# A change to a kernel

A Trainium2 kernel in raw Bass for eight cores. Each change is traced through the code before it is run; then its result is given, and at the end why.

## The inputs

From the reference program:

~~~python
kernel_name = 'mk_early_fusion_embed_d1_tok_img768_r4_5ec75c'
~~~

The reference program's inputs, by name, type and shape, before any split over the cores:

~~~text
x: float32 [32, 3, 96, 96]
x_txt: int32 [32, 128]
mask_BS_i1_0: int32 [32, 128]
L0_tok_gamma: float32 [3840]
L0_tok_beta: float32 [3840]
L0_tok_W: float32 [3840, 192]
L0_tok_b: float32 [192]
L0_txt_emb_word: float32 [8000, 192]
L0_txt_emb_pos: float32 [1024, 192]
L0_txt_emb_ln_s: float32 [192]
L0_txt_emb_ln_b: float32 [192]
L0_txt_Wq: float32 [4, 192, 192]
L0_txt_bq: float32 [4, 192]
L0_txt_Wk: float32 [4, 192, 192]
L0_txt_bk: float32 [4, 192]
L0_txt_Wv: float32 [4, 192, 192]
L0_txt_bv: float32 [4, 192]
L0_txt_Wo: float32 [4, 192, 192]
L0_txt_bo: float32 [4, 192]
L0_txt_ln1_s: float32 [4, 192]
L0_txt_ln1_b: float32 [4, 192]
L0_txt_W1: float32 [4, 192, 768]
L0_txt_b1: float32 [4, 768]
L0_txt_W2: float32 [4, 768, 192]
L0_txt_b2: float32 [4, 192]
L0_txt_ln2_s: float32 [4, 192]
L0_txt_ln2_b: float32 [4, 192]
L0_attn_Wi: float32 [192, 384]
L0_attn_bi: float32 [384]
L0_attn_Wconv: float32 [192, 4]
L0_attn_bconv: float32 [192]
L0_attn_Wdt: float32 [192, 192]
L0_attn_bdt: float32 [192]
L0_attn_WB: float32 [192, 3072]
L0_attn_bB: float32 [3072]
L0_attn_WC: float32 [192, 3072]
L0_attn_bC: float32 [3072]
L0_attn_A_log: float32 [192, 16]
L0_attn_D: float32 [192]
L0_attn_Wo: float32 [192, 192]
L0_attn_bo: float32 [192]
L0_ffn_slot_params: float32 [192, 8, 4]
L0_ffn_scale: float32 []
L0_ffn_W_down: float32 [8, 192, 24]
L0_ffn_b_down: float32 [8, 24]
L0_ffn_W_up: float32 [8, 24, 192]
L0_ffn_b_up: float32 [8, 192]
~~~

## The kernel

This version passes the check below. Parts that the changes do not touch are left out, as marked.

~~~python
from contextlib import ExitStack
import numpy as np
import concourse.bass as bass
from concourse import mybir
ALU = mybir.AluOpType
ACT = mybir.ActivationFunctionType
AX = mybir.AxisListType
F32 = mybir.dt.float32
BF16 = mybir.dt.bfloat16
F16 = mybir.dt.float16
I32 = mybir.dt.int32
P = 128
D = 192
D1 = D - P
NCORES = 8
B_ALL = 32
B = B_ALL // NCORES
S = 128
N_IMG = 36
T = N_IMG + S
L = 4
NH = 12
DH = D // NH
# ... lines 24 to 31 left out
NS = 16
KC = 4
W_SCALE = 64.0
Q_SCALE = DH ** -0.5 / W_SCALE
SLOTS = 32
NE = 8
NP_ = 4
# ... lines 39 to 47 stand in the diff
PASSES = ((0, 0, P), (1, 0, P), (0, 1, P), (2, 2, P), (3, 3, 97))
# ... lines 49 to 61 stand in the diff
        self.low_scale = sb("low_scale", [P, 1])
        self.b2_rows = sb("b2_rows", [P, 2, D])
# ... lines 64 to 67 left out
        self.attn_rows_loaded, self.ffn_rows_loaded = sem("attn_rows"), sem("ffn_rows")
        self.attn_high_done, self.attn_low_done = sem("attn_weights_high"), sem("attn_weights_low")
        self.ffn_high_done, self.ffn_low_done = sem("ffn_weights_high"), sem("ffn_weights_low")
    def load_attn(self, sp, l):
        w, raw = self.io["wqkv"][l], self.qkv_raw
        for dst, src in ((raw[:, 0], w[0:P]), (raw[0:D1, 1], w[P:D]), (raw[D1:P, 1], w[P:D]),
                         (raw[0:D1, 2], w[P:D]), (raw[D1:D1 + 1, 2], w[D:D + 1]), (raw[96:97, 2], w[D:D + 1])):
# ... lines 75 to 81 stand in the diff
    def load_ffn(self, sp, l):
        w, raw = self.io["w1"][l], self.w1_raw
        for dst, src in ((raw[:, 0], w[0:P]), (raw[0:D1, 1], w[P:D]), (raw[D1:P, 1], w[P:D]), (raw[0:D1, 2], w[P:D]),
                         (raw[D1:D1 + 1, 2], w[D:D + 1]), (raw[96:97, 2], w[D:D + 1]),
                         (self.w2_raw[:], self.io["w2"][l].rearrange("(c p) n -> p c n", p=P))):
            sp.dma_start(dst, src).then_inc(self.ffn_loaded, 16)
    def load_ffn_rows(self, sp, l):
        c = l % 2
        for dst, src in ((self.b2_rows[:, c], self.io["b2"][l].partition_broadcast(P)),
                         (self.ln2_s[:, c], self.io["ln2_s"][l].partition_broadcast(P)),
                         (self.ln2_b[:, c], self.io["ln2_b"][l].partition_broadcast(P))):
            sp.dma_start(dst, src).then_inc(self.ffn_rows_loaded, 16)
    def wait_attn_rows(self, engine, l):
        engine.wait_ge(self.attn_rows_loaded, 16 * self.N_ATTN_ROWS * (l + 1))
    def wait_ffn_rows(self, engine, l):
        engine.wait_ge(self.ffn_rows_loaded, 16 * self.N_FFN_ROWS * (l + 1))
    def attn_high(self, act, l):
# ... lines 99 to 102 left out
        scalar.mul(self.qkv_high3[:], self.qkv_raw[:, 2], self.low_scale[:, 0:1]).then_inc(self.attn_high_done, 1)
    def attn_low(self, dve, l):
        dve.wait_ge(self.attn_high_done, l + 1)
        vector = self.nc.vector
        w = self.qkv[:, l % 2]
        vector.scalar_tensor_tensor(w[:, 1], self.qkv_raw[:, 0], W_SCALE, w[:, 0], ALU.mult, ALU.subtract)
        vector.scalar_tensor_tensor(w[:, 3], self.qkv_raw[:, 2], W_SCALE, self.qkv_high3[:], ALU.mult, ALU.subtract).then_inc(self.attn_low_done, 1)
    def first_attn_low(self, pool):
        pool.wait_ge(self.attn_high_done, 1)
        w, raw, gpsimd = self.qkv[:, 0], self.qkv_raw, self.nc.gpsimd
        gpsimd.tensor_scalar(raw[:, 0:3:2], raw[:, 0:3:2], W_SCALE, None, ALU.mult).then_inc(self.attn_scaled, 1)
# ... lines 114 to 116 left out
    def ffn_high(self, act, l, part):
# ... lines 118 to 122 left out
        else:
            scalar.mul(self.w1_high3[:], self.w1_raw[:, 2], self.low_scale[:, 0:1])
            scalar.mul(self.w2[:, l % 2, 0], self.w2_raw[:], W_SCALE).then_inc(self.ffn_high_done, 1)
    def ffn_low(self, dve, l, part):
# ... lines 127 to 131 left out
        else:
            vector.scalar_tensor_tensor(w[:, 1], self.w1_raw[:, 0], W_SCALE, w[:, 0], ALU.mult, ALU.subtract)
            vector.scalar_tensor_tensor(w[:, 3], self.w1_raw[:, 2], W_SCALE, self.w1_high3[:], ALU.mult, ALU.subtract).then_inc(self.ffn_low_done, 1)
class SsmWeights:
    COLUMNS = NS * D // 4
    N_BUF = 2
    N_PIECES = 2 * NS * D // COLUMNS
    N_LOADS = 6
    def __init__(self, nc, sb, sem, io, low_scale):
# ... lines 141 to 147 stand in the diff
    def piece(self, i):
        name, w = (("wB", self.wB), ("wC", self.wC))[i // (self.N_PIECES // 2)]
        c = i % (self.N_PIECES // 2) * self.COLUMNS
        return name, w, slice(c, c + self.COLUMNS)
    def load(self, sp, i):
        name, _, at = self.piece(i)
        w, st = self.io[name][:, at], self.stage[:, i % self.N_BUF]
        if i >= self.N_BUF:
            sp.wait_ge(self.low_done, i - self.N_BUF + 1)
        for dst, src in ((st[:, 0], w[0:P]), (st[0:D1, 1], w[P:D]), (st[D1:P, 1], w[P:D]),
                         (st[0:D1, 2], w[P:D]), (st[D1:D1 + 1, 2], w[D:D + 1]), (st[96:97, 2], w[D:D + 1])):
            sp.dma_start(dst, src).then_inc(self.loaded[i % self.N_BUF], 16)
    def wait_loaded(self, engine, i):
        engine.wait_ge(self.loaded[i % self.N_BUF], 16 * self.N_LOADS * (i // self.N_BUF + 1))
    def make_high(self, act, i):
        _, w, at = self.piece(i)
        self.wait_loaded(act, i)
# ... lines 165 to 187 stand in the diff
def text_encoder(nc, io, sem, H, consts, weights, ssm_weights, small, key_bias, f_h, image_placed):
    ident, ident_bf, half, q_scale = (consts[k] for k in ("ident", "ident_bf", "half", "q_scale"))
    with ExitStack() as ctx:
        def sb(name, shape, dt=F32):
            return ctx.enter_context(nc.sbuf_tensor(name, shape, dt))
        def psum(name, shape, dt=F32):
            return ctx.enter_context(nc.psum_tensor(name, shape, dt))
# ... lines 195 to 202 stand in the diff
        rstd = sb("rstd", [P, 2])
        var_eps = sb("var_eps", [P, 2])
        h_b2 = sb("h_b2", [P, B, D])
        score = psum("txt_scores", [P, 4, 512])
        bank = [score[:, i] for i in range(4)] + [psum(f"txt_bank{i}", [P, 512]) for i in range(4, 8)]
# ... lines 208 to 211 left out
        shift = sb("shift", [P, 4, 3, S], BF16)
        probsT = sb("probsT", [P, 4, 3, S])
# ... lines 214 to 220 stand in the diff
        s_sc, s_max, s_shift, s_scT, s_exp = sem("scores_done"), sem("max_done"), sem("shift_done"), sem("scoresT_done"), sem("exp_done")
        s_q, s_kv = sem("q_done"), sem("kv_done")
        s_kh, s_qh = sem("k_high"), sem("q_high")
        s_qe, s_ke, s_qv = sem("q_copied"), sem("k_copied"), sem("q_valid_done")
        s_pv, s_rd, s_oTe = sem("pv_done"), sem("reciprocal_steps"), sem("oT_done")
        s_wo, s_xadd, s_st, s_stat = sem("wo_done"), sem("attn_added"), sem("attn_bn"), sem("attn_stats")
        s_h, s_pc, s_hb = sem("attn_h_written"), sem("attn_pool_steps"), sem("h_with_b2")
        s_ag, f_ag = sem("attn_aggr"), sem("ffn_aggr")
        f_1, f_g, f_2 = sem("ffn1_done"), sem("gelu_done"), sem("ffn2_done")
        f_c, f_st, f_stat = sem("ffn_added"), sem("ffn_bn"), sem("ffn_stats")
# ... lines 231 to 234 left out
        def attn_nth(g):
            return 2 * B * (g // B) + g % B
# ... lines 237 to 274 stand in the diff
            def _(pe):
                def x_transposed(n, u):
                    if n:
                        pe.wait_ge(s_xl, n)
                    nc.tensor.transpose(bank[7][:, 0:S], H[:, u, 0:P], ident[:])
                    nc.tensor.transpose(bank[7][0:D1, S:2 * S], H[:, u, P:D], ident[:]).then_inc(s_xT, 1)
                def attn_x_transposed(g):
                    l, u = divmod(g, B)
                    pe.wait_ge(f_h, g + 1 if l else B)
                    x_transposed(attn_nth(g), u)
                def ffn_x_transposed(w):
                    pe.wait_ge(s_h, w + 1)
                    x_transposed(ffn_nth(w), w % B)
                def project_q(g):
# ... lines 289 to 292 left out
                    if g:
                        pe.wait_ge(s_qe, g)
                        pe.wait_ge(s_xadd, g - u if u < 2 else g - 2)
                    if g and u == 0:
                        pe.wait_ge(f_g, 2 * (g - 2) + 2)
# ... lines 298 to 305 left out
                def project_kv(g):
# ... lines 307 to 309 left out
                    pe.wait_ge(s_xl, attn_nth(g) + 1)
                    pe.wait_ge(weights.attn_low_done, l + 1)
# ... lines 312 to 318 stand in the diff
                                             start=(k == 0), stop=(k == len(PASSES) - 1))
                    for k, (a, b, rows) in enumerate(PASSES):
                        last = nc.tensor.matmul(bank[5][:, 3 * S:4 * S], xT16[0:rows, par, b, :], w_qkv[0:rows, a, 6 * P:7 * P],
                                                start=(k == 0), stop=(k == len(PASSES) - 1))
                    last.then_inc(s_kv, 1)
                def scores(g):
                    u = g % B
                    pe.wait_ge(s_qe, g + 1)
# ... lines 327 to 338 stand in the diff
                                last = nc.tensor.matmul(bank[r][:, i * S:(i + 1) * S], q16[at, g % 2, i, :], k16[at, g % 2, 0, i, :],
                                                        start=False, stop=True, skip_group_check=True)
                        last.then_inc(s_sc, 1)
# ... lines 342 to 351 stand in the diff
                                last = nc.tensor.matmul(bank[r][:, i * S:(i + 1) * S], k16[at, g % 2, part, i, :], q_valid[at, g % 2, i, :],
                                                        start=False, stop=(part == 1), skip_group_check=True)
                    last.then_inc(s_scT, 1)
                def outputs(g):
                    u = g % B
                    pe.wait_ge(s_qh, g + 1)
                    if g:
# ... lines 359 to 376 stand in the diff
                    pe.wait_ge(s_oTe, g + 1)
                    pe.wait_ge(s_qe, min(g + 3, (l + 1) * B))
                    if g:
# ... lines 380 to 387 stand in the diff
                    pe.wait_ge(s_xl, ffn_nth(w) + 1)
                    if u == 0 and chunks[0] == 0:
                        pe.wait_ge(weights.ffn_low_done, l + 1)
# ... lines 391 to 396 stand in the diff
                        out = ffn1_banks(w)[c // 4][:, (c % 4) * S:(c % 4 + 1) * S]
                        for k, (a, b, rows) in enumerate(PASSES):
                            last = nc.tensor.matmul(out, w1[0:rows, a, c * P:(c + 1) * P], xT16[0:rows, w % 2, b, :],
                                                    start=(k == 0), stop=(k == len(PASSES) - 1))
                        if c in (3, NF - 1):
                            last.then_inc(f_1, 1)
# ... lines 403 to 410 stand in the diff
                        if c in (0, 4):
# ... lines 412 to 429 left out
                for l in range(L):
# ... lines 431 to 438 left out
                    for u in range(B):
# ... lines 440 to 452 left out
                        elif u + 1 < B:
                            ffn1(g, (0, 4))
                        else:
                            ffn1(g, (4, NF))
                            ffn1(g + 1)
                        if u + 3 < B:
                            attn_x_transposed(g + u + 3)
                        if u + 1 < B:
# ... lines 461 to 468 stand in the diff
                    if l + 1 < L:
                        attn_x_transposed(g + B)
                    ffn2(g + 2)
                    if l + 1 < L:
# ... lines 473 to 479 left out
            def _(act):
# ... lines 481 to 487 left out
                def x_high(n):
# ... lines 489 to 492 left out
                    nc.scalar.copy(xT16[0:D1, n % 2, 2:4, :],
                                   bank[7][0:D1, S:2 * S].unsqueeze(1).to_broadcast([D1, 2, S])).then_inc(s_xh, 1)
# ... lines 495 to 498 left out
                def high_kv(g):
# ... lines 500 to 504 left out
                    copy_v(g, bank[5], slice(0, 4)).then_inc(s_kh, 1)
                def high_qv(g):
# ... lines 507 to 510 left out
                    copy_v(g, bank[4], slice(4, 6)).then_inc(s_qh, 1)
                def probabilities(g, r0):
                    act.wait_ge(s_scT, 2 * g + r0 // 2 + 1)
                    if g:
                        act.wait_ge(s_pv, g)
                    nc.scalar.activation(probsT[:, r0:r0 + 2].rearrange("p r i s -> p r (i s)"), score[:, r0:r0 + 2, 0:3 * S],
                                         ACT.Exp).then_inc(s_exp, 1)
                def denominators(g):
# ... lines 519 to 527 stand in the diff
                    for k, (lo, hi) in enumerate(GELU_HALVES):
                        act.wait_ge(f_1, 2 * w + k + 1)
                        nc.scalar.activation(fT[:, w % 2, lo:hi], ffn1_banks(w)[k], ACT.Gelu, scale=1.0 / W_SCALE).then_inc(f_g, 1)
                        act.wait_ge(f_g, 2 * w + k + 1)
# ... lines 532 to 537 left out
                for l in range(L):
# ... lines 539 to 547 left out
                    for u in range(B - 1):
# ... lines 549 to 557 left out
                            x_high(attn_nth(g + u + 3))
# ... lines 559 to 566 stand in the diff
                    gelu(g)
                    x_high(ffn_nth(g + 2))
                    gelu(g + 1)
                    gelu(g + 2)
# ... lines 571 to 587 stand in the diff
                    dve.wait_ge(s_xh, n + 1)
                    nc.vector.tensor_tensor(xT16[:, n % 2, 1, :], bank[7][:, 0:S], xT16[:, n % 2, 0, :], ALU.subtract)
                    nc.vector.tensor_tensor(xT16[D1:P, n % 2, 2, :], bank[7][0:D1, S:2 * S], xT16[0:D1, n % 2, 3, :],
                                            ALU.subtract).then_inc(s_xl, 1)
                def low_k(g):
                    dve.wait_ge(s_kh, g + 1)
                    nc.vector.scalar_tensor_tensor(k16[:, g % 2, 1].rearrange("p t s -> p (t s)"), bank[5][:, 0:3 * S], 1.0 / W_SCALE,
# ... lines 595 to 602 left out
                def residual(g):
                    l, u = divmod(g, B)
                    dve.wait_ge(s_wo, g + 1)
                    if u >= 2:
                        dve.wait_ge(s_h, g - 1)
                    elif l:
                        dve.wait_ge(f_h, B + g - 1)
                    nc.vector.tensor_tensor(xres[:, u % 2, :], bank[4][:, 0:D], H[:, u, :], ALU.add).then_inc(s_xadd, 1)
# ... lines 611 to 618 left out
                def residual_stats(g):
# ... lines 620 to 622 left out
                    dve.wait_ge(s_xadd, g + 1)
                    centred(g % 2, g, s_st, s_ag, s_stat, weights.ln1_s[:, l % 2])
                def attention_norm(g):
# ... lines 626 to 628 left out
                    nc.vector.scalar_tensor_tensor(H[:, u, :], xres[:, g % 2, :], rstd[:, g % 2:g % 2 + 1], weights.ln1_b[:, l % 2],
                                                   ALU.mult, ALU.add).then_inc(s_h, 1)
                def ffn_norm(w):
# ... lines 632 to 635 left out
                    nc.vector.scalar_tensor_tensor(H[:, u, :], xres[:, w % 2, :], rstd[:, w % 2:w % 2 + 1], weights.ln2_b[:, l % 2],
                                                   ALU.mult, ALU.add).then_inc(f_h, 1)
                def negative_max(g, r0):
                    dve.wait_ge(s_sc, 2 * g + r0 // 2 + 1)
                    if g:
                        dve.wait_ge(s_shift, 4 * (g - 1) + r0 + 2)
                    nc.vector.tensor_reduce(neg_max[:, r0:r0 + 2, :], score[:, r0:r0 + 2, 0:3 * S].rearrange("p r (i s) -> p r i s", i=3),
                                            AX.X, ALU.max, negate=True).then_inc(s_max, 1)
                def normalise(g):
# ... lines 645 to 652 stand in the diff
                        nc.vector.tensor_tensor(fT16[:, w % 2, 1, lo:hi], fT[:, w % 2, lo:hi], fT16[:, w % 2, 0, lo:hi], ALU.subtract).then_inc(f_fl, 1)
                def ffn_residual(w):
# ... lines 655 to 658 left out
                    if u >= 2:
                        dve.wait_ge(f_h, B + w - 1)
                    else:
                        dve.wait_ge(s_h, w + 3)
                    nc.vector.scalar_tensor_tensor(xres[:, par, :], ffn2_out(w), 1.0 / W_SCALE, h_b2[:, u, :], ALU.mult, ALU.add).then_inc(f_c, 1)
                    dve.wait_ge(f_c, w + 1)
# ... lines 665 to 671 stand in the diff
                nc.vector.memset(ones_v[:], 1.0).then_inc(s_const, 1)
                dve.wait_ge(s_nk, 1)
                nc.vector.tensor_scalar(no_key[:], row_max[:], 0.5 * MASKED, None, ALU.is_le).then_inc(s_nk, 1)
                nc.vector.memset(ssm_weights.stage[:, :, 2], 0.0).then_inc(s_const, 1)
                dve.wait_ge(s_const, 2)
                nc.vector.memset(ones_v[:, DH:2 * DH], 0.0)
# ... lines 678 to 680 left out
                nc.vector.tensor_scalar(pad_row[:, 1:], no_keys[0:1], float(N_PAD), None, ALU.mult).then_inc(s_valid, 1)
# ... lines 682 to 689 left out
                for l in range(L):
# ... lines 691 to 702 left out
                    for u in range(B - 1):
# ... lines 704 to 716 left out
                        if u + 2 < B:
# ... lines 718 to 736 stand in the diff
                    gelu_low(g)
# ... lines 738 to 740 left out
                        small.setup_slots(dve)
# ... lines 742 to 747 stand in the diff
                    ffn_norm(g + 1)
                    if l + 1 < L:
# ... lines 750 to 757 left out
                    if l + 1 < L:
                        halves_q(g + B)
                        gelu_low(g + 3)
                        negative_max(g + B, 0)
# ... lines 762 to 767 stand in the diff
                def attention_rstd(g):
                    par = g % 2
                    pool.wait_ge(s_stat, g + 1)
                    if g % B >= 2:
                        pool.wait_ge(s_h, g - 1)
                    elif g >= B:
                        pool.wait_ge(f_h, B + g - 1)
                    nc.gpsimd.tensor_tensor(rstd[:, par:par + 1], var_eps[:, par:par + 1], half[:], ALU.pow).then_inc(s_pc, 1)
                def ffn_rstd(w):
                    par = w % 2
                    pool.wait_ge(f_stat, w + 1)
                    if w % B >= 2:
                        pool.wait_ge(f_h, B + w - 1)
                    else:
                        pool.wait_ge(s_h, w + 3)
                    nc.gpsimd.tensor_tensor(rstd[:, par:par + 1], var_eps[:, par:par + 1], half[:], ALU.pow).then_inc(f_pc, 1)
                def h_plus_b2(w):
# ... lines 785 to 787 left out
                    pool.wait_ge(s_h, w + 1)
                    nc.gpsimd.tensor_tensor(h_b2[:, u, :], H[:, u, :], weights.b2_rows[:, l % 2], ALU.add).then_inc(s_hb, 1)
                def shifts(g, r0):
                    pool.wait_ge(s_max, 2 * g + r0 // 2 + 1)
                    if g:
                        pool.wait_ge(s_scT, 2 * (g - 1) + r0 // 2 + 1)
                    for r in (r0, r0 + 1):
                        nc.gpsimd.tensor_tensor(shift[:, r], key_bias[:, g % B:g % B + 1, :].to_broadcast([P, 3, S]),
                                                neg_max[:, r].unsqueeze(2).to_broadcast([P, 3, S]), ALU.add).then_inc(s_shift, 1)
# ... lines 797 to 804 left out
                for l in range(L):
# ... lines 806 to 813 left out
                    for u in range(B - 1):
# ... lines 815 to 818 left out
                        if u + 2 < B:
# ... lines 820 to 827 stand in the diff
                    h_plus_b2(g + LAST)
                    for u in range(B - 1):
                        ffn_rstd(g + u)
                    if l + 1 < L:
# ... lines 832 to 834 left out
def text_layout(x):
    def with_bias(w, b):
        return np.concatenate([w, b[:, None, :]], axis=1)
    wq = with_bias(x["L0_txt_Wq"], x["L0_txt_bq"])
    wk = with_bias(x["L0_txt_Wk"], x["L0_txt_bk"])
    wv = with_bias(x["L0_txt_Wv"], x["L0_txt_bv"])
    wq_tiles = np.zeros((L, D + 1, 3 * P), np.float32)
    wk_tiles = np.zeros((L, D + 1, 3 * P), np.float32)
    for r in range(4):
        for i, h in enumerate(HEADS_OF_GROUP[r]):
# ... lines 845 to 855 stand in the diff
        emb_ln_s=x["L0_txt_emb_ln_s"], emb_ln_b=x["L0_txt_emb_ln_b"],
        wqkv=np.concatenate([wq_tiles, wk_tiles, wv], axis=2), wo=wo,
        w1=with_bias(x["L0_txt_W1"], x["L0_txt_b1"]), w2=x["L0_txt_W2"], b2=x["L0_txt_b2"],
# ... lines 859 to 866 left out
def patch_embedding(nc, io, sem, H, H_img, consts, weights, small, key_bias, f_h, s_back):
    ident, half, band, q_scale = consts["ident"], consts["half"], consts["band"], consts["q_scale"]
    R = TOK_ROWS
    with ExitStack() as ctx:
        def sb(name, shape, dt=F32):
            return ctx.enter_context(nc.sbuf_tensor(name, shape, dt, side="right"))
# ... lines 873 to 877 left out
        mult = sb("tok_mult", [P, WF])
# ... lines 879 to 914 left out
        with nc.Block() as block:
            @block.sync
            def _(sp):
# ... lines 918 to 944 left out
            def _(dve):
# ... lines 946 to 1026 left out
            def _(act):
# ... lines 1028 to 1046 left out
            def _(pool):
# ... lines 1048 to 1063 left out
            def _(pe):
# ... lines 1065 to 1097 left out
    mult = np.zeros((3, 18, 18), np.float32)
# ... lines 1099 to 1111 left out
        self.engine, self.semaphore, self.per, self.j, self.n = engine, semaphore, per, j, 0
# ... lines 1113 to 1116 left out
    def wait(self, n=None):
# ... lines 1118 to 1123 left out
        self.nc, self.io = nc, io
# ... lines 1125 to 1133 left out
        self.scale = sb("slot_scale", [P, 1])
# ... lines 1135 to 1140 left out
        io = self.io
        for dst, src in ((self.raw0[:], io["slot_params"][0:P]), (self.raw1[:], io["slot_params"][P:D]),
                         (self.scale[:], io["slot_scale"].partition_broadcast(P)), (self.a_log[:], io["a_log"])):
            sp.dma_start(dst, src).then_inc(self.l_s, 16)
    def load_late(self, sp):
        io = self.io
        for dst, src in ((self.wconv[:], io["wconv"]), (self.wi0[:], io["wi"][0:P]), (self.wi1[:], io["wi"][P:D + 1]),
                         (self.wdt0[:], io["wdt"][0:P]), (self.wdt1[:], io["wdt"][P:D + 1]),
                         (self.wso0[:], io["wso"][0:P]), (self.wso1[:], io["wso"][P:2 * P]), (self.bso[:], io["bso"][0].partition_broadcast(P)),
                         (self.wd0[:], io["wd"][0:P]), (self.wd1[:], io["wd"][P:D + 1]), (self.wu[:], io["wu"])):
# ... lines 1151 to 1183 left out
def ssm_and_slots(nc, io, sem, H, H_img, consts, ssm_weights, small):
# ... lines 1185 to 1188 left out
    with ExitStack() as ctx:
        def sb(name, shape, dt=F32):
            return ctx.enter_context(nc.sbuf_tensor(name, shape, dt))
# ... lines 1192 to 1194 left out
        with ExitStack() as tmp:
# ... lines 1196 to 1234 left out
            with nc.Block() as block:
                @block.tensor
                def _(pe):
                    def one_tile(tile, bank, w0, w1, c0, x0, x1, done):
                        at = slice(c0 + tile * P, c0 + (tile + 1) * P)
# ... lines 1240 to 1272 left out
                        one_tile(tile, pb[6 + tile], wdt0, wdt1, 0, uc[:, 0].rearrange("p s t -> p (s t)"), uc1[:], F["D"])
# ... lines 1274 to 1348 left out
                def _(act):
# ... lines 1350 to 1415 left out
                    def scan_steps(j, first, last_pair):
# ... lines 1417 to 1419 left out
                        for n in range(UNITS):
# ... lines 1421 to 1423 left out
                            nc.scalar.activation(decay[:, n % 2, :, 1:], dt[:, j, segment(n)].rearrange("p (s t) -> p s t", s=2)[:, :, 1:], ACT.Exp,
                                                 scale=a_neg[:, n:n + 1]).then_inc(s_a, 1)
# ... lines 1426 to 1443 left out
                def _(dve):
# ... lines 1445 to 1558 left out
                    def back_softmax(j):
# ... lines 1560 to 1573 left out
                        nc.vector.tensor_tensor(dexp[:, 1, :].rearrange("p (s t) -> p s t", s=2), dview,
                                                dmax[:, 2, :].unsqueeze(2).to_broadcast([SLOTS, 2, T]), ALU.mult).then_inc(K["cd"], 1)
# ... lines 1576 to 1610 left out
                    front_norm_a(0)
# ... lines 1612 to 1619 stand in the diff
                    front_skip(0)
# ... lines 1621 to 1624 left out
                    for piece in (back_yg, back_residual, back_statistics, back_norm, back_normalise, back_max, back_softmax, back_dtok):
                        piece(NPAIR - 1)
                @block.gpsimd
                def _(pool):
# ... lines 1629 to 1671 left out
def slot_experts(nc, io, sem, H, H_img, xt0, xt1, c_all, pb, small):
    with ExitStack() as ctx:
        def sb(name, shape, dt=F32):
            return ctx.enter_context(nc.sbuf_tensor(name, shape, dt))
# ... lines 1676 to 1686 left out
        with nc.Block() as block:
            @block.sync
            def _(sp):
# ... lines 1690 to 1695 left out
            def _(pe):
# ... lines 1697 to 1707 left out
                for b in range(B):
                    at = slice(SLOTS * b, SLOTS * (b + 1))
# ... lines 1710 to 1712 left out
            def _(act):
# ... lines 1714 to 1724 left out
            def _(dve):
# ... lines 1726 to 1739 left out
        return np.concatenate([w, b[None]], axis=0)
# ... lines 1741 to 1767 left out
def build(nc, io):
    with ExitStack() as ctx:
        def sb(name, shape, dt=F32):
            return ctx.enter_context(nc.sbuf_tensor(name, shape, dt))
        def sem(name):
            return ctx.enter_context(nc.semaphore(name))
# ... lines 1774 to 1776 left out
        ident_bf = sb("ident_bf", [P, P], BF16)
# ... lines 1778 to 1780 left out
        half = sb("half", [P, 1])
        consts = dict(ident=ident, ident_bf=ident_bf, ident_h=ident_h, band=band, band_f=band_f, half=half, q_scale=sb("q_scale", [P, 1]))
        key_bias = sb("key_bias", [P, B, S], BF16)
        f_h, image_placed = sem("layer_h_written"), sem("tok_rows_placed")
# ... lines 1785 to 1787 left out
        with ExitStack() as text_ctx:
# ... lines 1789 to 1792 left out
            ssm_weights = SsmWeights(nc, right_sb, sem, io, weights.low_scale)
# ... lines 1794 to 1796 left out
def kernel(**inputs):
# ... lines 1798 to 1805 left out
    io = {}
    shared = {name: np.ascontiguousarray(a) for name, a in shared.items()}
    for name, a in {**shared, **own[0]}.items():
        io[name] = nc.dram_tensor(f"in_{name}", a.shape, mybir.dt.from_np(a.dtype), kind="ExternalInput").ap()
    io["out"] = nc.dram_tensor("out_h", (B, T, D), F32, kind="ExternalOutput").ap()
# ... lines 1811 to 1814 left out
~~~

## The check

Each version is built for the chip and then run in the instruction-level simulator with its race detector on. The run must end, and the outputs must be finite and agree with the reference within bounds. A version can fail by a data race, a semaphore race, a deadlock, NaN or inf, wrong values, a read of memory that it has not written, or a refusal by the build. The simulator fills memory that was never written with NaN and refuses most reads of bytes that still belong to an earlier tile.

## Change 1, to the kernel above

~~~diff
--- before.py
+++ after.py
@@ -39,9 +39,6 @@
 HID = 24
 HEADS_OF_GROUP = [(2, 3, 8), (6, 7, 9), (0, 1, 10), (4, 5, 11)]
 ROW_GROUP = (1, 3, 0, 2)
-PAIR_TILES = ((1, 3, 4), (0, 2, 5))
-HALF_OF_GROUP = (0, 0, 1, 1)
-OD = 96
 def load_table(nc, table):
     nc.scalar.add_instruction(mybir.InstLoadActFuncSet(name=nc.get_next_instruction_name(), act_func_set_id=table, ins=[], outs=[]))
 QKV = 6 * P + D
@@ -49,13 +46,13 @@
 class TextWeights:
     N_ATTN = 6
     N_FFN = 7
-    N_ATTN_ROWS = 3
+    N_ATTN_ROWS = 4
     N_FFN_ROWS = 3
     def __init__(self, nc, sb, sem, io):
         self.nc, self.io = nc, io
         self.qkv_raw, self.qkv = sb("w_qkv_raw", [P, 3, QKV]), sb("w_qkv", [P, 2, 4, QKV], F16)
         self.qkv_high3 = sb("w_qkv_high3", [P, QKV], F16)
-        self.wo = sb("wo", [OD + 1, 2, 2, D])
+        self.wo0, self.wo1 = sb("wo0", [P, 2, D]), sb("wo1", [D1 + 1, 2, D])
         self.w1_raw, self.w2_raw = sb("w1_raw", [P, 3, FF]), sb("w2_raw", [P, NF, D])
         self.w1, self.w2 = sb("w1", [P, 2, 4, FF], F16), sb("w2", [P, 2, 2, NF, D], F16)
         self.w1_high3 = sb("w1_high3", [P, FF], F16)
@@ -75,7 +72,7 @@
             sp.dma_start(dst, src).then_inc(self.attn_loaded, 16)
     def load_attn_rows(self, sp, l):
         c = l % 2
-        for dst, src in ((self.wo[:, c], self.io["wo"][l]),
+        for dst, src in ((self.wo0[:, c], self.io["wo"][l, 0:P]), (self.wo1[:, c], self.io["wo"][l, P:D + 1]),
                          (self.ln1_s[:, c], self.io["ln1_s"][l].partition_broadcast(P)),
                          (self.ln1_b[:, c], self.io["ln1_b"][l].partition_broadcast(P))):
             sp.dma_start(dst, src).then_inc(self.attn_rows_loaded, 16)
@@ -141,7 +138,7 @@
         self.nc, self.io, self.low_scale = nc, io, low_scale
         self.wB, self.wC = (sb(n, [P, 4, NS * D], F16) for n in ("wB", "wC"))
         self.loaded = [sem(f"stage_loaded{i}") for i in range(self.N_BUF)]
-        self.high_done, self.slow_high_done, self.low_done = sem("ssm_weights_high"), sem("ssm_weights_high_pool"), sem("ssm_weights_low")
+        self.high_done, self.low_done = sem("ssm_weights_high"), sem("ssm_weights_low")
     def stage_buffers(self, sb):
         self.stage = sb("stage", [P, self.N_BUF, 3, self.COLUMNS])
         self.high = sb("high", [P, self.N_BUF, self.COLUMNS], F16)
@@ -165,23 +162,9 @@
         self.nc.scalar.mul(w[:, 0, at], self.stage[:, i % self.N_BUF, 0], W_SCALE)
         self.nc.scalar.mul(w[:, 2, at], self.stage[:, i % self.N_BUF, 1], W_SCALE)
         self.nc.scalar.mul(self.high[:, i % self.N_BUF], self.stage[:, i % self.N_BUF, 2], self.low_scale[:, 0:1]).then_inc(self.high_done, 1)
-    def make_high_slowly(self, pool, i, part):
-        _, w, at = self.piece(i)
-        self.wait_loaded(pool, i)
-        st, gpsimd = self.stage[:, i % self.N_BUF], self.nc.gpsimd
-        if part == 0:
-            gpsimd.tensor_scalar(w[:, 0, at], st[:, 0], W_SCALE, None, ALU.mult)
-        elif part == 1:
-            gpsimd.tensor_scalar(w[:, 2, at], st[:, 1], W_SCALE, None, ALU.mult)
-        else:
-            gpsimd.tensor_scalar(self.high[:, i % self.N_BUF], st[:, 2], self.low_scale[:, 0:1], None,
-                                 ALU.mult).then_inc(self.slow_high_done, 1)
     def make_low(self, dve, i):
         _, w, at = self.piece(i)
-        if i % 2 and i + 1 < self.N_PIECES:
-            dve.wait_ge(self.slow_high_done, i // 2 + 1)
-        else:
-            dve.wait_ge(self.high_done, (i + 1) // 2 + 1)
+        dve.wait_ge(self.high_done, i + 1)
         st, vector = self.stage[:, i % self.N_BUF], self.nc.vector
         vector.scalar_tensor_tensor(w[:, 1, at], st[:, 0], W_SCALE, w[:, 0, at], ALU.mult, ALU.subtract)
         vector.scalar_tensor_tensor(w[:, 3, at], st[:, 2], W_SCALE, self.high[:, i % self.N_BUF], ALU.mult, ALU.subtract).then_inc(self.low_done, 1)
@@ -195,8 +178,9 @@
         xT16 = sb("xT16", [P, 2, 4, S], F16)
         v_sb = sb("v_sb", [P, 2, NH // 2, 3 * DH])
         ones_v = sb("ones_v", [P, 3 * DH])
-        oT = sb("oT", [OD + 1, 2, S])
-        r_den = sb("r_den", [OD, 2, S])
+        oT0, oT1 = sb("oT0", [P, S]), sb("oT1", [D1 + 1, S])
+        log_den = sb("log_den", [P, 2, S])
+        r_den0, r_den1 = sb("r_den0", [P, S]), sb("r_den1", [D1, S])
         xres = sb("xres", [P, 2, D])
         stats = sb("stats", [P, 6])
         mv = sb("mv", [P, 2, 2])
@@ -214,7 +198,7 @@
         fT, fT16 = sb("fT", [P, 2, NF * S]), sb("fT16", [P, 2, 2, NF * S], F16)
         row_max, no_key = sb("row_max", [P, B]), sb("no_key", [P, B], BF16)
         valid = sb("valid", [P, B, S], F16)
-        pad_row, ones_row = sb("pad_row", [1, 1 + B, S], BF16), sb("ones_row", [1, OD], BF16)
+        pad_row, ones_row = sb("pad_row", [1, 1 + B, S], BF16), sb("ones_row", [1, P], BF16)
         s_const = sem("txt_constants_set")
         s_nk, s_nkp, s_valid = sem("no_key_steps"), sem("no_key_spread"), sem("valid_done")
         s_xT, s_xh, s_xl = sem("xT_done"), sem("xT_high"), sem("xT_low")
@@ -237,38 +221,40 @@
         def ffn_nth(w):
             return 2 * B * (w // B) + B + w % B
         def ffn1_banks(w):
-            return (bank[5][:], bank[0][:, 0:256]) if w % 2 == 0 else (bank[1], bank[2][:, 0:256])
+            first, second = ((5, 0), (1, 2), (3, 4), (1, 2))[w % B]
+            return bank[first][:, 0:512], bank[second][:, 0:256]
         def ffn2_out(w):
-            return bank[3 if w % B == 1 else 6][:, 0:D]
+            return bank[0 if w % B == 1 else 6][:, 0:D]
         with nc.Block() as block:
             @block.sync
             def _(sp):
-                def load_raw(l):
+                def load_attn(l):
                     sp.wait_ge(weights.attn_low_done, l)
                     weights.load_attn(sp, l)
+                def load_ffn(l):
                     sp.wait_ge(weights.ffn_low_done, l)
                     weights.load_ffn(sp, l)
                 def load_rows(l):
-                    sp.wait_ge(s_h, B * (l - 1) + 1)
+                    if l >= 2:
+                        sp.wait_ge(s_h, B * (l - 1))
                     weights.load_attn_rows(sp, l)
-                    sp.wait_ge(f_h, B * l + 1)
+                    sp.wait_ge(f_h, B * l)
                     weights.load_ffn_rows(sp, l)
-                load_raw(1)
+                load_attn(1)
+                load_ffn(1)
                 sp.wait_ge(s_const, 2)
                 ssm_weights.load(sp, 0)
                 ssm_weights.load(sp, 1)
+                load_rows(1)
                 small.load_late(sp)
-                load_raw(2)
-                load_rows(1)
-                ssm_weights.load(sp, 2)
-                load_rows(2)
-                ssm_weights.load(sp, 3)
-                load_raw(3)
-                ssm_weights.load(sp, 4)
-                load_rows(3)
-                ssm_weights.load(sp, 5)
-                ssm_weights.load(sp, 6)
-                ssm_weights.load(sp, 7)
+                for l in range(2, L):
+                    load_attn(l)
+                    ssm_weights.load(sp, 2 * l - 2)
+                    load_ffn(l)
+                    load_rows(l)
+                    ssm_weights.load(sp, 2 * l - 1)
+                ssm_weights.load(sp, 2 * L - 2)
+                ssm_weights.load(sp, 2 * L - 1)
                 small.wait_late(sp)
                 sp.wait_ge(image_placed, 16 * B)
             @block.tensor
@@ -312,7 +298,7 @@
                     if g:
                         pe.wait_ge(s_ke, g)
                     if g and u == 0:
-                        pe.wait_ge(f_g, 2 * (g - 2) + 2)
+                        pe.wait_ge(f_g, 2 * (g - B) + 1)
                     for t in (3, 4, 5):
                         for k, (a, b, rows) in enumerate(PASSES):
                             nc.tensor.matmul(bank[5][:, (t - 3) * S:(t - 2) * S], w_qkv[0:rows, a, t * P:(t + 1) * P], xT16[0:rows, par, b, :],
@@ -327,12 +313,13 @@
                     pe.wait_ge(s_kh, g + 1)
                     if g and u == 0:
                         pe.wait_ge(f_g, 2 * g)
+                        pe.wait_ge(f_c, g - 2)
+                    for r in range(4):
+                        if g and r % 2 == 0:
+                            pe.wait_ge(s_exp, 2 * (g - 1) + r // 2 + 1)
+                        nc.tensor.matmul(bank[r][:, 0:3 * S].rearrange("p (i s) -> p i s", i=3), ident_bf[:],
+                                         key_bias[:, u:u + 1, :].to_broadcast([P, 3, S]), start=True, stop=True)
                     for r0 in (0, 2):
-                        if g:
-                            pe.wait_ge(s_exp, 2 * (g - 1) + r0 // 2 + 1)
-                        for r in (r0, r0 + 1):
-                            nc.tensor.matmul(bank[r][:, 0:3 * S].rearrange("p (i s) -> p i s", i=3), ident_bf[:],
-                                             key_bias[:, u:u + 1, :].to_broadcast([P, 3, S]), start=True, stop=True)
                         for i in range(3):
                             for r in (r0, r0 + 1):
                                 at = slice(32 * ROW_GROUP[r], 32 * ROW_GROUP[r] + 32)
@@ -342,10 +329,12 @@
                 def scores_by_key(g, r0):
                     pe.wait_ge(s_ke, g + 1)
                     pe.wait_ge(s_qv, g + 1)
-                    pe.wait_ge(s_shift, 4 * g + r0 + 2)
+                    for r in (r0, r0 + 1):
+                        pe.wait_ge(s_shift, 4 * g + r + 1)
+                        for i in range(3):
+                            nc.tensor.matmul(bank[r][:, i * S:(i + 1) * S], shift[:, r, i, :], ident_bf[:], start=(i == 0), stop=True,
+                                             skip_group_check=True)
                     for i in range(3):
-                        for r in (r0, r0 + 1):
-                            nc.tensor.matmul(bank[r][:, i * S:(i + 1) * S], shift[:, r, i, :], ident_bf[:], start=True, stop=True)
                         for part in range(2):
                             for r in (r0, r0 + 1):
                                 at = slice(32 * ROW_GROUP[r], 32 * ROW_GROUP[r] + 32)
@@ -359,18 +348,21 @@
                         pe.wait_ge(s_oTe, g)
                     if g and u == 0:
                         pe.wait_ge(f_c, g)
-                    nc.tensor.matmul(bank[6][0:OD, :].rearrange("p (a t s) -> p a t s", a=2, t=2), ones_row[:], pad_row[:, 0:2 + u:1 + u].unsqueeze(2).to_broadcast([1, 2, 2, S]), start=True, stop=True)
-                    for half in range(2):
-                        pe.wait_ge(s_exp, 2 * g + half + 1)
+                    pe.wait_ge(s_exp, 2 * g + 2)
+                    nc.tensor.matmul(bank[6][:].rearrange("p (a t s) -> p a t s", a=2, t=2), ones_row[:],
+                                     pad_row[:, 0:2 + u:1 + u].unsqueeze(2).to_broadcast([1, 2, 2, S]), start=True, stop=True)
+                    for den, tile in ((0, 0), (1, 0), (None, 1)):
                         for odd in range(2):
-                            for den in range(2):
-                                for c, pair in enumerate(PAIR_TILES[half]):
-                                    r = next(r for r in range(4) if 2 * pair + odd in HEADS_OF_GROUP[r])
-                                    i = HEADS_OF_GROUP[r].index(2 * pair + odd)
-                                    at = slice(DH * odd, DH * odd + 2 * DH)
-                                    out = bank[6][32 * c:32 * (c + 1), (2 * den + half) * S:(2 * den + half + 1) * S]
-                                    last = nc.tensor.matmul(out, ones_v[:, at] if den else v_sb[:, g % 2, pair, at], probsT[:, r, i, :],
-                                                            start=False, stop=(odd == 1), skip_group_check=True)
+                            for c in range(4):
+                                pair = c if tile == 0 else 4 + c % 2
+                                sums = den if tile == 0 else c // 2
+                                h = 2 * pair + odd
+                                r = next(r for r in range(4) if h in HEADS_OF_GROUP[r])
+                                i = HEADS_OF_GROUP[r].index(h)
+                                at = slice(DH * odd, DH * odd + 2 * DH)
+                                out = bank[6][32 * c:32 * (c + 1), (2 * sums + tile) * S:(2 * sums + tile + 1) * S]
+                                last = nc.tensor.matmul(out, ones_v[:, at] if sums else v_sb[:, g % 2, pair, at], probsT[:, r, i, :],
+                                                        start=False, stop=(odd == 1), skip_group_check=True)
                     last.then_inc(s_pv, 1)
                 def project_o(g):
                     l, u = divmod(g, B)
@@ -380,8 +372,8 @@
                         pe.wait_ge(s_xadd, g)
                     if u == 0:
                         weights.wait_attn_rows(pe, l)
-                    nc.tensor.matmul(bank[4][:, 0:D], oT[0:OD, 0], weights.wo[0:OD, l % 2, 0], start=True, stop=False)
-                    nc.tensor.matmul(bank[4][:, 0:D], oT[:, 1], weights.wo[:, l % 2, 1], start=False, stop=True).then_inc(s_wo, 1)
+                    nc.tensor.matmul(bank[4][:, 0:D], oT0[:], weights.wo0[:, l % 2], start=True, stop=False)
+                    nc.tensor.matmul(bank[4][:, 0:D], oT1[:], weights.wo1[:, l % 2], start=False, stop=True).then_inc(s_wo, 1)
                 def ffn1(w, chunks=(0, NF)):
                     l, u = divmod(w, B)
                     w1 = weights.w1[:, l % 2]
@@ -391,6 +383,8 @@
                         pe.wait_ge(s_ke, B * (l + 1))
                     elif u < 2:
                         pe.wait_ge(s_exp, 2 * B * (l + 1))
+                    elif u == 2:
+                        pe.wait_ge(s_xadd, B * (l + 1))
                     else:
                         pe.wait_ge(f_g, 2 * (w - 2) + 2)
                     for c in range(*chunks):
@@ -403,8 +397,10 @@
                 def ffn2(w):
                     l, u = divmod(w, B)
                     w2 = weights.w2[:, l % 2]
-                    if u < 2:
+                    if u == 0:
                         pe.wait_ge(s_oTe, B * (l + 1))
+                    elif u == 1:
+                        pe.wait_ge(f_g, 2 * w)
                     else:
                         pe.wait_ge(f_c, w - (u == 2))
                     for c in range(NF):
@@ -461,8 +457,8 @@
                             scores_by_key(g + u + 1, 2)
                         project_o(g + u)
                     ffn_x_transposed(g + 2)
+                    ffn1(g + 2)
                     ffn2(g)
-                    ffn1(g + 2)
                     ffn_x_transposed(g + 3)
                     ffn2(g + 1)
                     ffn1(g + 3)
@@ -519,9 +515,11 @@
                     act.wait_ge(s_pv, g + 1)
                     if g:
                         act.wait_ge(s_oTe, g)
-                    nc.scalar.activation(r_den[:].rearrange("p t s -> p (t s)"), bank[6][0:OD, 2 * S:4 * S], ACT.Ln).then_inc(s_rd, 1)
+                    nc.scalar.activation(log_den[:, 0], bank[6][:, 2 * S:3 * S], ACT.Ln)
+                    nc.scalar.activation(log_den[D1:P, 1], bank[6][D1:P, 3 * S:4 * S], ACT.Ln).then_inc(s_rd, 1)
                     act.wait_ge(s_rd, 2 * g + 1)
-                    nc.scalar.activation(r_den[:], r_den[:], ACT.Exp, scale=-1.0).then_inc(s_rd, 1)
+                    nc.scalar.activation(r_den0[:], log_den[:, 0], ACT.Exp, scale=-1.0)
+                    nc.scalar.activation(r_den1[:], log_den[D1:P, 1], ACT.Exp, scale=-1.0).then_inc(s_rd, 1)
                 def gelu(w):
                     if w >= 2:
                         act.wait_ge(f_2, w - 1)
@@ -559,8 +557,8 @@
                         probabilities(g + u + 1, 2)
                         if u == 1 and l + 1 < L:
                             weights.attn_high(act, l + 1)
-                        if u == 2 and l:
-                            ssm_weights.make_high(act, 2 * l - 2)
+                        if u == 2:
+                            ssm_weights.make_high(act, 2 * l)
                     x_high(ffn_nth(g + 1))
                     denominators(g + LAST)
                     load_table(nc, GELU_SET)
@@ -571,17 +569,16 @@
                     x_high(ffn_nth(g + 3))
                     if l + 1 < L:
                         weights.ffn_high(act, l + 1, 0)
-                    else:
-                        ssm_weights.make_high(act, 2 * L - 2)
                     gelu(g + 3)
+                    if l + 1 == L:
+                        ssm_weights.make_high(act, 2 * l + 1)
                     if l + 1 < L:
                         x_high(attn_nth(g + B))
                         high_kv(g + B)
                         x_high(attn_nth(g + B + 1))
                         high_qv(g + B)
                         weights.ffn_high(act, l + 1, 1)
-                    else:
-                        ssm_weights.make_high(act, 2 * L - 1)
+                        ssm_weights.make_high(act, 2 * l + 1)
             @block.vector
             def _(dve):
                 def x_low(n):
@@ -645,8 +642,8 @@
                     dve.wait_ge(s_rd, 2 * g + 2)
                     if g:
                         dve.wait_ge(s_wo, g)
-                    nc.vector.tensor_tensor(oT[0:OD].rearrange("p t s -> p (t s)"), bank[6][0:OD, 0:2 * S],
-                                            r_den[:].rearrange("p t s -> p (t s)"), ALU.mult).then_inc(s_oTe, 1)
+                    nc.vector.tensor_tensor(oT0[:], bank[6][:, 0:S], r_den0[:], ALU.mult)
+                    nc.vector.tensor_tensor(oT1[0:D1], bank[6][0:D1, S:2 * S], r_den1[:], ALU.mult).then_inc(s_oTe, 1)
                 def gelu_low(w):
                     for k, (lo, hi) in enumerate(GELU_HALVES):
                         dve.wait_ge(f_fh, 2 * w + k + 1)
@@ -665,7 +662,7 @@
                     centred(par, w, f_st, f_ag, f_stat, weights.ln2_s[:, l % 2])
                 nc.vector.tensor_reduce(row_max[:], key_bias[:], AX.X, ALU.max).then_inc(s_nk, 1)
                 nc.vector.memset(xT16[:, :, 3], 1.0)
-                nc.vector.memset(oT[:], 1.0)
+                nc.vector.memset(oT1[:], 1.0)
                 nc.vector.memset(ones_row[:], 1.0)
                 nc.vector.memset(pad_row[:], 0.0)
                 nc.vector.memset(v_sb[:], 0.0)
@@ -718,19 +715,15 @@
                             halves_q(g + u + 2)
                         if u + 3 < B:
                             x_low(attn_nth(g + u + 3))
-                        if u == 0 and l >= 2:
-                            ssm_weights.make_low(dve, 2 * l - 3)
+                        if u == 0 and l:
+                            ssm_weights.make_low(dve, 2 * l - 1)
+                        if u == 2 and l + 1 < L:
+                            weights.attn_low(dve, l + 1)
                     residual(g + LAST - 1)
                     residual_stats(g + LAST - 1)
                     x_low(ffn_nth(g + 1))
                     normalise(g + LAST)
                     attention_norm(g + LAST - 1)
-                    if l + 1 < L:
-                        weights.attn_low(dve, l + 1)
-                    if l:
-                        ssm_weights.make_low(dve, 2 * l - 2)
-                        if l == L - 1:
-                            ssm_weights.make_low(dve, 2 * l - 1)
                     residual(g + LAST)
                     residual_stats(g + LAST)
                     weights.wait_ffn_rows(dve, l)
@@ -742,6 +735,7 @@
                     ffn_residual(g)
                     gelu_low(g + 1)
                     ffn_norm(g)
+                    ssm_weights.make_low(dve, 2 * l)
                     x_low(ffn_nth(g + 3))
                     ffn_residual(g + 1)
                     gelu_low(g + 2)
@@ -762,6 +756,7 @@
                         negative_max(g + B, 2)
                     else:
                         ffn_residual(g + 3)
+                        ssm_weights.make_low(dve, 2 * l + 1)
                         ffn_norm(g + 3)
             @block.gpsimd
             def _(pool):
@@ -820,8 +815,6 @@
                             valid_q(g + u + 2)
                         if u:
                             h_plus_b2(g + u - 1)
-                        if l:
-                            ssm_weights.make_high_slowly(pool, 2 * l - 1, u)
                     attention_rstd(g + LAST - 1)
                     h_plus_b2(g + LAST - 1)
                     attention_rstd(g + LAST)
@@ -845,11 +838,7 @@
             for a in (i * P + 32 * ROW_GROUP[r], i * P + 32 * ROW_GROUP[r] + DH):
                 wq_tiles[:, :, a:a + DH] = wq[:, :, DH * h:DH * h + DH]
                 wk_tiles[:, :, a:a + DH] = wk[:, :, DH * h:DH * h + DH]
-    wo = np.zeros((L, OD + 1, 2, D), np.float32)
-    for t, pairs in enumerate(PAIR_TILES):
-        for c, pair in enumerate(pairs):
-            wo[:, 32 * c:32 * (c + 1), t] = x["L0_txt_Wo"][:, 32 * pair:32 * (pair + 1)]
-    wo[:, OD, 1] = x["L0_txt_bo"]
+    wo = with_bias(x["L0_txt_Wo"], x["L0_txt_bo"])
     return dict(
         q_scale=np.where(np.arange(P) % 32 < DH, 0.0, Q_SCALE).astype(np.float32)[:, None],
         emb=x["L0_txt_emb_word"], pos=x["L0_txt_emb_pos"][:S],
@@ -1612,8 +1601,6 @@
                     nc.vector.memset(xT1[:], 1.0)
                     nc.vector.memset(u_pad[:], 0.0).then_inc(s_set, 1)
                     front_norm_b(0)
-                    for piece in range(ssm_weights.N_PIECES - 2, ssm_weights.N_PIECES):
-                        ssm_weights.make_low(dve, piece)
                     dve.wait_ge(s_set, 2)
                     for k in range(KC):
                         front_conv(0, k)
~~~

### Trace

1. Hunks in order.
 - Constants: `PAIR_TILES`, `HALF_OF_GROUP`, `OD` go.
 - `TextWeights`: `N_ATTN_ROWS` 3 to 4; `wo` becomes `wo0` [128,2,192] and `wo1` [65,2,192]; `load_attn_rows` issues four DMAs.
 - `SsmWeights`: the pool helper and its semaphore go; `make_low` waits `high_done >= i + 1`.
 - Tiles: `oT0`, `oT1`, `log_den`, `r_den0`, `r_den1`; `ones_row` becomes [1,128].
 - `ffn1_banks`, `ffn2_out`: banks (5,0),(1,2),(3,4),(1,2); bank 0 for u = 1.
 - SP: loads reordered; new thresholds in `load_rows`.
 - PE: waits in `project_kv`, `scores`, `scores_by_key`, `outputs`, `ffn1`, `ffn2`; the matmuls' operands in `project_o`; `ffn1(g + 2)` moves ahead of `ffn2(g)`.
 - ACT, DVE, Pool: denominators, normalise, places of `make_high`, `make_low`, `attn_low`.
 - Host `wo` layout; two `make_low` calls leave the SSM block.

2. Shapes of the output projection. `io["wo"]` is now [L,193,192]. `[l, 0:P]` gives 128 rows into `wo0`, `[l, P:D + 1]` gives 65 into `wo1`. `memset(oT1[:], 1.0)` makes row 64 the bias row, and `normalise` writes rows 0 to 63 only. K is 128 and then 65. Four DMAs match `N_ATTN_ROWS = 4`, so the threshold is 64 per layer.

3. Do head sums land where they are read? For (0,0) and (1,0), c = 0..3 takes pairs 0..3 at partitions 32c, columns 0:S and 2S:3S. For (None,1), c = 0,1 gives values of pairs 4,5 at partitions 0:64, columns S:2S; c = 2,3 gives sums of pairs 4,5 at partitions 64:128, columns 3S:4S. `denominators` reads `bank[6][D1:P, 3 * S:4 * S]` and writes `r_den1` on 64 partitions, and `normalise` multiplies it with `bank[6][0:D1, S:2 * S]`. The first matmul starts all 512 columns on 128 partitions, so every later matmul accumulates. The layout agrees. `r_den0` and `r_den1` are overwritten only after `s_oTe >= g`.

4. `scores_by_key`: with `start=(i == 0)`, can i = 1 add old scores? The Trainium skill on PSUM says a first matmul clears the bits over the whole 2 KiB bank for the quadrants written. Output spans 128 partitions, so i = 1 and i = 2 find clear bits and overwrite. `s_shift >= 4 * g + r + 1` follows the maximum's read of both banks. This closes.

5. Banks of the FFN, taking layer 0 (w = 0..3). `ffn1(2)` uses banks 3 and 4 after `s_xadd >= 4`, so `residual(3)` has read bank 4, and the chain behind it contains the last exps of bank 3. `ffn2(1)` uses bank 0 after `f_g >= 2`: gelu(0) has read bank 0. `ffn2(2)` waits `f_c >= 1`, `ffn2(3)` waits `f_c >= 3`, both for bank 6. Next layer, g = 4: `project_kv` waits `f_g >= 1`, the half of gelu(0) that reads bank 5. `project_q` waits `f_g >= 6`, gelu(2) complete, freeing bank 4. `scores(4)` waits `f_g >= 8` and `f_c >= 2`, so `ffn2_out(1)` in bank 0 has been read. No conflict.

6. Can `ffn1(g + 2)` ahead of `ffn2(g)` deadlock? It needs `residual(g + 3)` and `x_low(ffn_nth(g + 2))`. `project_o(g + 3)` is earlier on PE. ACT does `gelu(g)`, then `x_high(ffn_nth(g + 2))`; gelu(g) needs `ffn1(g)`, already issued, and `f_2` from the previous layer. The DVE line for `x_low(ffn_nth(g + 2))` is left out. `gelu(g + 2)` needs `f_2 >= g + 1`, and `ffn2(g)` waits for nothing of it. No cycle shows in the printed lines.

7. SSM pieces. `make_high(2l)` at u = 2, `make_high(2l+1)` at layer end; `make_low(2l)` at layer end, `make_low(2l+1)` in the next layer at u = 0, or at the end for l = 3. `load(2)` needs `low_done >= 1` (end of layer 0), `load(3)` needs 2 (layer 1, u = 0), `load(7)` needs 6 (layer 3, u = 0). All eight are produced, and in order, so removal in the SSM block is covered. `high` is reused only after `load(i)` waited on `make_low(i-2)`. `attn_low(l + 1)` at u = 2 follows ACT's `attn_high` at u = 1.

8. SBUF growth: `oT` and `r_den` gave 2048 bytes per partition, the five new tiles give 512+512+1024+512+512 = 3072, `ones_row` adds 64, `wo` stays at 3072. About 1 KiB more; the total cannot be formed.

9. `load_rows`, bytes first. Rows of layer 2 overwrite slot 0. `s_h >= 4` means all layer-0 attention norms are done, which covers `wo0`, `ln1_s`, `ln1_b`. `f_h >= 8` means the embedding's four plus layer 0's four. Layer 3: `s_h >= 8`, `f_h >= 12`. The buffers are safe.

10. `load_rows`, semaphores. Are two generations on one semaphore separated by the consumer's wait? Before: `sp.wait_ge(s_h, B * (l - 1) + 1)` required the first attention norm of layer l-1, which lies behind `weights.wait_attn_rows(pe, l)` of that layer; `f_h >= B * l + 1` did likewise for the FFN rows. Now both +1 are gone, and layer 1 has no `s_h` wait at all.

11. Run it for FFN rows. Layer 1's three DMAs go out after `f_h >= 4`, met when the embedding is written; `ffn_rows_loaded` then heads from 48 to 96. A consumer is `wait_ffn_rows(dve, 1)`, threshold 96, placed after `residual_stats(7)` in layer 1. Layer 2's DMAs need `attn_low_done >= 2`, `low_done >= 1`, `ffn_low_done >= 2`, `s_h >= 4`, `f_h >= 8`. The weights for `ffn_low_done >= 2` are those layer 1's `ffn1(4)` needs, ahead of `project_o(7)` and so ahead of that DVE wait. The other four are met by layer-0 work, or, for `attn_low_done`, by DVE at l = 0, u = 2. Nothing in the list has observed layer 1's three DMAs finish. Six DMAs can be outstanding on the semaphore, and the wait for 96 can be met by a mix of generations.

12. Does issuing both from SP save it? The Trainium skill's DMA page states that completion is not FIFO per issuing engine and that two DMAs in flight sharing a semaphore let a wait pass early. So queue order closes nothing. The kernel's own `self.loaded[i % self.N_BUF]` separates staged loads by semaphore for this hazard.

13. Attention rows have the same gap. Layer 1's four DMAs are issued with no `s_h` wait, while PE's layer-0 wait for 64 may be unmet; the four of layer 0 are started in left-out lines, so a wait hidden there might cover that pair. Layer 2's need only `s_h >= 4`, while the wait for 128 belongs to `project_o(4)`; whether `ffn_low_done >= 2` comes after that depends on left-out lines. The FFN case does not need either.

14. Weighing: data layout, PSUM bits, banks, SSM staging and PE order hold as printed. The fault is the loss of the +1 thresholds in `load_rows`: the waits on `ffn_rows_loaded`, and probably on `attn_rows_loaded`, can be met by increments of different layers. It is a fault of missing order, so the race detector should meet it even where the timing would give right numbers. The forecast is a semaphore race; the remaining doubt is whether the checker treats same-queue DMA increments as ordered.

Verdict before the run: it fails with a semaphore race (chance of passing: 25 in 100).

### Result

The version failed with a semaphore race.

~~~text
SemaphoreRace: PE (I-872) waits for semaphore $111 attn_rows >= 64, which can be met by SP (I-84) (incremented it to 16), SP (I-85) (incremented it to 32), SP (I-86) (incremented it to 48), SP (I-87) (incremented it to 64) and also by SP (I-444) (incremented it to 80), SP (I-445) (incremented it to 96), SP (I-446) (incremented it to 112), SP (I-447) (incremented it to 128): on hardware the wait may pass after either.
~~~

## Trying a fix

Steps 10 and 13 found it: with no `s_h` wait at l = 1, I-444 to I-447 raise `attn_rows` to 128 while PE's I-872 may still wait for layer 0's 64. Restoring both +1 thresholds in `load_rows` also mends step 11's `ffn_rows_loaded`; `small.load_late` moves ahead of the longer wait.

~~~diff
--- before.py
+++ after.py
@@ -236,8 +236,7 @@
                     weights.load_ffn(sp, l)
                 def load_rows(l):
-                    if l >= 2:
-                        sp.wait_ge(s_h, B * (l - 1))
+                    sp.wait_ge(s_h, B * (l - 1) + 1)
                     weights.load_attn_rows(sp, l)
-                    sp.wait_ge(f_h, B * l)
+                    sp.wait_ge(f_h, B * l + 1)
                     weights.load_ffn_rows(sp, l)
                 load_attn(1)
@@ -246,6 +245,6 @@
                 ssm_weights.load(sp, 0)
                 ssm_weights.load(sp, 1)
+                small.load_late(sp)
                 load_rows(1)
-                small.load_late(sp)
                 for l in range(2, L):
                     load_attn(l)
~~~

Each norm that raises `s_h` or `f_h` past a layer boundary follows that layer's row waits, so the next increments are ordered behind them. The risk is a deadlock: `ssm_weights.load(3)` now waits for `f_h >= 9`. `ffn_norm(4)` supplies that before `make_high(3)` is needed, and piece 2 is loaded earlier; layer 2 repeats the pattern. A hidden second fault in left-out lines remains the main doubt. Chance of passing: 82 in 100.

The patched version passed the check.

The pass confirms that the reported pair is ordered. The patch cures the fault; the patched version was not run on a chip. It gives up the earlier row loads: layer 1's attention rows now wait for the first attention norm. The code shows the same gap for the FFN rows, and `B * l + 1` mends it. Neither that line nor the move of `small.load_late(sp)` was tested alone.

## Why change 1 failed

The rule comes from the message and from the Trainium skill on DMA: in-flight DMAs that share a semaphore fill each other's count, and one issuing engine gives no completion order. Before the change, `s_h >= 1` protected these lines, because the first attention norm lies behind `project_o(0)` and its `weights.wait_attn_rows(pe, l)`.

A chip can be harmed: different slots protect the old bytes, but PE may read `wo0` or `wo1` of layer 0 before it has landed.

The trace in hindsight. Right outcome and cause. Steps 10, 12 and 13 decided it. Step 13 described the very pair in the message, but step 14 ranked it second, as "probably", behind the FFN rows. Step 13's doubt about a hidden wait is settled: none orders that pair. Step 14's doubt about same-queue DMAs is settled too.

The FFN race of step 11 was not run alone; the patched version restores `f_h >= B * l + 1`. Step 6 rested on a left-out DVE line. The patched version keeps step 6's PE order, so that order builds and runs.

To carry over. When a wait before a reload is loosened, check that the slot is free and also check the semaphore that the loads share. The new load's increments must come after the consumer's wait for the previous load, or after the increments which that wait counts; either order is enough.
